# A change to a kernel

A Trainium2 kernel in raw Bass. Each change is traced through the code before it is run; then its result is given, and at the end why.

## The inputs

From the reference program:

~~~python
kernel_name = 'mk_gnn_resnorm_d2_gnn_r8_6d0a05'
~~~

The reference program's inputs, by name, type and shape:

~~~text
x: float32 [50000, 16]
src: int32 [850000]
dst: int32 [850000]
edge_type_6: int32 [850000]
edge_type_8: int32 [850000]
L0_gnn_W: float32 [5, 8, 8]
L0_gnn_Bv: float32 [5, 8]
L1_gnn_W1: float32 [8, 16, 16]
L1_gnn_root1: float32 [16, 16]
L1_gnn_b1: float32 [16]
L1_gnn_W2: float32 [8, 16, 16]
L1_gnn_root2: float32 [16, 16]
L1_gnn_b2: float32 [16]
~~~

## The kernel

This version passes the check below. Parts that the changes do not touch are left out, as marked.

~~~python
import concourse.bass as bass
from concourse import mybir
from contextlib import ExitStack
F32 = mybir.dt.float32
BF16 = mybir.dt.bfloat16
U16 = mybir.dt.uint16
I16 = mybir.dt.int16
I32 = mybir.dt.int32
ALU = mybir.AluOpType
ACT = mybir.ActivationFunctionType
AX = mybir.AxisListType
P = 128
FEAT = 16
NODES1 = 50000
EDGES = 850000
CH = 8
NODES0 = NODES1 // CH
ROW0 = CH * FEAT
TYPES0 = 5
RELS = 8
EPS = 1e-5
TILES = 6656
LISTS = P
PER = TILES // LISTS
COLS = PER * P
LAST_VALID = EDGES - (LISTS - 1) * COLS
FULL_TILES = EDGES // P
WINS = -(-NODES1 // P)
STEPS = 7040
SPAN_BITS = 6
SPAN = 1 << SPAN_BITS
SPANS = STEPS // SPAN
UNIT_BITS = 4
UNIT = 1 << UNIT_BITS
UNITS = SPAN // UNIT
GROUP = 8
GROUPS = STEPS // GROUP
RING = 13
RTILES = RING * SPAN
TURNS = TILES // RTILES
HOLD = -(-(WINS - 1 + SPAN - 1) // SPAN)
ACC_WINS = 400
WINS0 = -(-NODES0 // P)
TAIL0 = NODES0 - (WINS0 - 1) * P
SPAN0 = 32
RING0 = 4
RTILES0 = RING0 * SPAN0
BLOCKS0 = TILES // SPAN0
PER_ROUND = 8
TILE_ROUNDS = BLOCKS0 // PER_ROUND
ROUNDS = -(-(FULL_TILES + WINS0) // (SPAN0 * PER_ROUND))
GATES = 220
PARTS = 8
EARLY = 8
TPW = 7
SETS = WINS0 // TPW
CHUNK = TPW * CH
LAST_UNIT = FULL_TILES + 1 - (TILES - UNIT)
UNITS0 = SPAN0 // UNIT
assert 0 < LAST_UNIT <= UNIT and ROUNDS * PER_ROUND * UNITS0 <= SPANS * UNITS
assert TILES == TURNS * RTILES and TILES * P >= EDGES and STEPS >= FULL_TILES + WINS
assert STEPS - (WINS - 1) <= TILES and ACC_WINS >= WINS - 1 + GROUP and WINS0 == SETS * TPW
assert ROUNDS * PER_ROUND <= GATES and HOLD + 1 < RING and RING0 >= 3
class Steps:
    def __init__(self, eng, sem, done=0):
        self.eng, self.sem, self.n, self.done = eng, sem, 0, done
    def __call__(self, ins):
        ins.then_inc(self.sem, 1)
        self.n += 1
    def wait(self):
        self.eng.wait_ge(self.sem, self.done + self.n)
class Scope:
    def __init__(self, nc, ctx, prefix):
        self.nc, self.ctx, self.prefix = nc, ctx, prefix
        self.sems = []
        ctx.callback(self.clear)
    def clear(self):
        if self.sems:
            self.nc.clear_and_free_semaphores(self.sems)
            self.nc.all_engine_barrier()
    def sb(self, name, shape, dt=F32):
        return self.ctx.enter_context(self.nc.sbuf_tensor(f"{self.prefix}_{name}", shape, dt))
    def ps(self, name, shape):
        return self.ctx.enter_context(self.nc.psum_tensor(f"{self.prefix}_{name}", shape, F32))
    def sem(self, name):
        self.sems.append(self.nc.alloc_semaphore(name=f"{self.prefix}_{name}"))
        return self.sems[-1]
    def block(self):
        return self.ctx.enter_context(self.nc.Block())
def fetch(pool, out, table, idx, count, landed):
    for j in range(count):
        pool.indirect_dma_start(out=out[:, j, :], out_offset=None, in_=table,
                                in_offset=bass.IndirectOffsetOnAxis(ap=idx[:, j:j + 1], axis=0)).then_inc(landed, 16)
def load_x(eng, env, x_sb, landed):
    eng.dma_start(x_sb[:, 0:WINS0 - 1, :], env.x[0:(WINS0 - 1) * P * CH, :]
                  .rearrange("(t n o) b -> n t (o b)", n=P, o=CH)).then_inc(landed, 16)
    eng.dma_start(x_sb[0:TAIL0, WINS0 - 1, :], env.x[(WINS0 - 1) * P * CH:NODES1, :]
                  .rearrange("(n o) b -> n (o b)", o=CH)).then_inc(landed, 16)
LIST_PARTS = ((0, 112), (112, 127))
def load_list(eng, to, frm, landed):
    for a, z in LIST_PARTS:
        eng.dma_start(to[a:z, :], frm[a * COLS:z * COLS].rearrange("(p c) -> p c", c=COLS)).then_inc(landed, 16)
    eng.dma_start(to[LISTS - 1:LISTS, 0:LAST_VALID],
                  frm[(LISTS - 1) * COLS:EDGES].rearrange("(p c) -> p c", p=1)).then_inc(landed, 16)
def stage_edges(nc, env):
    width = TYPES0 * ROW0
    with ExitStack() as ctx:
        s = Scope(nc, ctx, "ed")
        src = s.sb("src", [P, COLS], I32)
        typ6 = s.sb("typ6", [P, COLS], I32)
        typ8 = s.sb("typ8", [P, COLS], I32)
        flat = s.sb("flat", [P, COLS])
        x_sb = s.sb("x_sb", [P, WINS0, ROW0])
        mix = s.sb("mix", [P, width])
        rep = s.sb("rep", [P, TYPES0 * CH])
        lane = s.sb("lane", [P, FEAT])
        bias_in = s.sb("bias_in", [3, TYPES0 * CH])
        bias_rest = s.sb("bias_rest", [3, 2, TYPES0 * CH])
        bias_part = s.sb("bias_part", [3, 3, TYPES0 * CH], BF16)
        bias_row = s.sb("bias_row", [3, width], BF16)
        one_row = s.sb("one_row", [3, P], BF16)
        ones = s.sb("ones", [P, P])
        x_turned = s.sb("x_turned", [P, 2, P])
        out = s.sb("out", [P, 2, width])
        last_i = s.sb("last_i", [P, PER], I32)
        last_w = s.sb("last_w", [P, PER])
        win_id = s.sb("win_id", [P, WINS])
# ... lines 128 to 136 left out
        slot0_i = s.sb("slot0_i", [P, SPAN], I32)
        step_v = s.sb("step_v", [P, SPAN], I16)
        step_v0 = s.sb("step_v0", [P, SPAN], I16)
        first_w = s.sb("first_w", [P, SPAN // GROUP], I32)
        first_w0 = s.sb("first_w0", [P, SPAN // GROUP], I32)
        gate_w = s.sb("gate_w", [P, 2], I32)
        need = s.sb("need", [P, UNITS], I32)
        got = s.sb("got", [P, 2, SPAN // PARTS, P], I32)
        pad = s.sb("pad", [16, (TILES * P - EDGES) // 16], I32)
# ... lines 146 to 148 left out
        bend_ps = wide_ps[0][:, :, :].rearrange("p a b -> p (a b)")
        small_in, x_in, last_in, src_in, type6_in, type8_in, dst_stored, padded, iotas = map(s.sem, (
            "small_in", "x_in", "last_in", "src_in", "type6_in", "type8_in", "dst_stored", "padded", "iotas"))
        mix_ready, turned, back, multiplied, read_out, step = map(s.sem, (
            "mix_ready", "turned", "back", "multiplied", "read_out", "step"))
        below_ready, bend_ready, steps_ready, tables_ready, tables_out, tables_back = map(s.sem, (
            "below_ready", "bend_ready", "steps_ready", "tables_ready", "tables_out", "tables_back"))
        got_in, got_ready, got_turned, got_used = [s.sem(f"got_in{b}") for b in range(PARTS)], s.sem("got_ready"), s.sem(
            "got_turned"), s.sem("got_used")
        idx0_ready, idx1_ready, wide_turned, wide_read, idx_out = map(s.sem, (
            "idx0_ready", "idx1_ready", "wide_turned", "wide_read", "idx_out"))
        stored = [s.sem(f"stored{b}") for b in range(2)]
        block = s.block()
        table0 = env.table0.rearrange("(n r) f -> n (r f)", n=NODES0)
# ... lines 163 to 165 left out
        def _(sp):
            sp.wait_ge(padded, 1)
            strided = env.dst[0:FULL_TILES * P].rearrange("(t q) -> t q", q=P)[:, P - 1:P]
            for a, z in LIST_PARTS:
                sp.dma_start(last_i[a:z, :], strided[a * PER:z * PER, :].rearrange("(p k) q -> p (k q)", k=PER)
                             ).then_inc(last_in, 16)
            left = FULL_TILES - (LISTS - 1) * PER
            sp.dma_start(last_i[LISTS - 1:LISTS, 0:left], strided[(LISTS - 1) * PER:, :].rearrange(
                "(p k) q -> p (k q)", k=left)).then_inc(last_in, 16)
            sp.wait_ge(padded, 2)
            load_x(sp, env, x_sb, x_in)
            sp.dma_start(env.dst_d[0:EDGES].rearrange("(a b) -> a b", a=2000),
                         env.dst.rearrange("(a b) -> a b", a=2000)).then_inc(dst_stored, 16)
            sp.dma_start(env.dst_d[EDGES:].rearrange("(a b) -> a b", a=16), pad[:, :]).then_inc(dst_stored, 16)
            sp.dma_start(env.gate_t[0:1, 0:BLOCKS0], env.dst[0:(BLOCKS0 - 1) * SPAN0 * P + 1]
                         [0::SPAN0 * P].rearrange("(a k) -> a k", a=1)).then_inc(dst_stored, 16)
            sp.wait_ge(padded, 5)
            load_list(sp, src, env.src, src_in)
            load_list(sp, typ6, env.type6, type6_in)
            load_list(sp, typ8, env.type8, type8_in)
            for t in range(WINS0):
                rows = TAIL0 if t == WINS0 - 1 else P
                sp.wait_ge(read_out, t + 1)
                sp.dma_start(table0[t * P:t * P + rows, :], out[0:rows, t % 2, :]).then_inc(stored[t % 2], 16)
            sp.wait_ge(tables_ready, 1)
            for to, frm in ((env.step_d, step_v), (env.step0_d, step_v0)):
                sp.dma_start(to.rearrange("(p j) -> p j", j=SPAN), frm[0:SPANS, :]).then_inc(tables_out, 16)
            for to, frm in ((env.first_d, first_w), (env.first0_d, first_w0)):
                sp.dma_start(to.rearrange("(p j) -> p j", j=SPAN // GROUP), frm[0:SPANS, :]).then_inc(tables_out, 16)
            sp.dma_start(env.gate_d.rearrange("(p j) -> p j", j=2), gate_w[0:SPANS, :]).then_inc(tables_out, 16)
            sp.dma_start(env.need_d.rearrange("(p j) -> p j", j=UNITS), need[0:SPANS, :]).then_inc(tables_out, 16)
            sp.wait_ge(tables_out, 96)
            for to, frm in ((env.steps, env.step_d), (env.steps0, env.step0_d), (env.firsts, env.first_d),
                            (env.firsts0, env.first0_d), (env.gate_w, env.gate_d), (env.needs, env.need_d)):
                sp.dma_start(to[:, :], frm.rearrange("(a k) -> a k", a=1)).then_inc(tables_back, 16)
            sp.wait_ge(wide_read, batches)
            sp.dma_start(env.idx0_d, typ6[:, :]).then_inc(idx_out, 16)
            sp.wait_ge(wide_read, 2 * batches)
            sp.dma_start(env.idx1_d, typ8[:, :]).then_inc(idx_out, 16)
            sp.wait_ge(idx_out, 32)
            sp.wait_ge(tables_back, 96)
            sp.wait_ge(dst_stored, 48)
            for b in range(2):
                sp.wait_ge(stored[b], 16 * ((WINS0 + 1 - b) // 2))
        @block.gpsimd
        def _(pool):
            nc.gpsimd.iota(win_id[:, :], pattern=[[1, WINS]], base=0, channel_multiplier=0,
                           allow_small_or_imprecise_dtypes=True).then_inc(iotas, 1)
            nc.gpsimd.iota(step_id[:, :], pattern=[[1, SPAN]], base=0, channel_multiplier=SPAN,
                           allow_small_or_imprecise_dtypes=True).then_inc(iotas, 1)
            nc.gpsimd.iota(env.lane_id[:, :], pattern=[[1, P]], base=0, channel_multiplier=0,
                           allow_small_or_imprecise_dtypes=True).then_inc(iotas, 1)
            nc.gpsimd.iota(env.rel_id[:, :], pattern=[[1, RELS]], base=0, channel_multiplier=0,
                           allow_small_or_imprecise_dtypes=True).then_inc(iotas, 1)
            pool.wait_ge(steps_ready, 1)
            pool.wait_ge(dst_stored, 48)
            rows = env.dst_d.rearrange("(t q) -> t q", q=P)
            for b in range(PARTS):
                if b > 1:
                    pool.wait_ge(got_turned, (b - 1) * part // 4)
                fetch(pool, got[0:SPANS, b % 2], rows, step_i[0:SPANS, b * part:(b + 1) * part], part, got_in[b])
        @block.scalar
        def _(act):
            for i in range(CH):
                act.dma_start(rep[i * FEAT:(i + 1) * FEAT, :],
                              env.w0[i:i + 1, :].to_broadcast([FEAT, TYPES0 * CH])).then_inc(small_in, 16)
            act.dma_start(bias_in[:, :], env.b0.rearrange("(a t) o -> a (t o)", a=1).to_broadcast([3, TYPES0 * CH])).then_inc(small_in, 16)
            act.dma_start(env.ident[:, :], env.eye).then_inc(small_in, 16)
            def table_rows(a, z):
                for t in range(a, z):
                    act.wait_ge(turned, t + 1)
                    if t > 1:
                        act.wait_ge(multiplied, t - 1)
                    nc.scalar.copy(x_turned[:, t % 2, :], turn_ps[t % 2][:, 0:P]).then_inc(back, 1)
                    if t > a:
                        read(t - 1)
                read(z - 1)
            def read(t):
                act.wait_ge(multiplied, t + 1)
                if t > 1:
                    act.wait_ge(stored[t % 2], 16 * (t // 2))
                nc.scalar.copy(out[:, t % 2, 0:512], mul_ps[t % 2][:, 0, :])
                nc.scalar.copy(out[:, t % 2, 512:width], mul_ps[t % 2][:, 1, 0:width - 512]).then_inc(read_out, 1)
            def turned_lists(to, done, a, z):
                view = to[:, :].rearrange("q (p k) -> q k p", k=PER)
                for n in range(a, z):
                    act.wait_ge(wide_turned, done + n + 1)
                    nc.scalar.copy(view[:, 4 * n:4 * n + 4, :], wide_ps[n % 2][:, :, :]).then_inc(wide_read, 1)
            by_step = env.local[:, :].rearrange("e (p j) -> e j p", j=SPAN)
            def local_slots(b):
                for n in range(b * part // 4, (b + 1) * part // 4):
                    act.wait_ge(got_turned, n + 1)
                    nc.scalar.copy(by_step[:, 4 * n:4 * n + 4, :], turn_ps[n % 2][:, :].rearrange(
                        "e (j p) -> e j p", j=4)[:, :, 0:SPANS]).then_inc(got_used, 1)
            table_rows(0, EARLY)
            table_rows(EARLY, WINS0)
            act.wait_ge(idx0_ready, 1)
            local_slots(0)
            local_slots(1)
            turned_lists(typ6, 0, 0, 6)
            local_slots(2)
            turned_lists(typ6, 0, 6, batches)
            for b in range(3, PARTS):
                local_slots(b)
            act.wait_ge(idx1_ready, 1)
            turned_lists(typ8, batches, 0, batches)
        @block.tensor
        def _(pe):
            pe.wait_ge(small_in, 16 * (CH + 2))
            pe.wait_ge(mix_ready, 1)
            pe.wait_ge(x_in, 32)
            def turn(t):
                if t > 1:
                    pe.wait_ge(back, t - 1)
                nc.tensor.transpose(turn_ps[t % 2][:, 0:P], x_sb[:, t, :], env.ident[:, :]).then_inc(turned, 1)
            def table_rows(a, z):
                turn(a)
                for t in range(a, z):
                    if t + 1 < z:
                        turn(t + 1)
                    pe.wait_ge(back, t + 1)
                    if t > 1:
                        pe.wait_ge(read_out, t - 1)
                    for k, (c, d) in enumerate(((0, 512), (512, width))):
                        nc.tensor.matmul(mul_ps[t % 2][:, k, 0:d - c], x_turned[:, t % 2, :], mix[:, c:d],
                                         start=True, stop=False)
                        last = nc.tensor.matmul(mul_ps[t % 2][:, k, 0:d - c], one_row[:, :], bias_row[:, c:d],
                                                start=False, stop=True)
                    last.then_inc(multiplied, 1)
            def turn_lists(ready, done, a, z):
                pe.wait_ge(ready, 1)
                for n in range(a, z):
                    if done + n > 1:
                        pe.wait_ge(wide_read, done + n - 1)
                    for j in range(4):
                        k = 4 * n + j
                        last = nc.tensor.transpose(wide_ps[n % 2][:, j, :], flat[:, k * P:(k + 1) * P], env.ident[:, :])
                    last.then_inc(wide_turned, 1)
            def local_slots(b):
                pe.wait_ge(got_ready, b + 1)
                for n in range(b * part // 4, (b + 1) * part // 4):
                    if n > 1:
                        pe.wait_ge(got_used, n - 1)
                    for j in range(4):
                        k = (4 * n + j) % part
                        last = nc.tensor.transpose(turn_ps[n % 2][:, j * P:j * P + SPANS],
                                                   got[0:SPANS, b % 2, k, :].bitcast(F32), env.ident[0:SPANS, 0:SPANS])
                    last.then_inc(got_turned, 1)
            table_rows(0, EARLY)
            pe.wait_ge(below_ready, 1)
            nc.tensor.matmul(bend_ps[:, 0:WINS], ones[:, :], below[:, :], start=True, stop=True
                             ).then_inc(bend_ready, 1)
            table_rows(EARLY, WINS0)
            pe.wait_ge(back, WINS0)
            local_slots(0)
            local_slots(1)
            pe.wait_ge(steps_ready, 1)
            turn_lists(idx0_ready, 0, 0, 6)
            local_slots(2)
            turn_lists(idx0_ready, 0, 6, batches)
            for b in range(3, PARTS):
                local_slots(b)
            turn_lists(idx1_ready, batches, 0, batches)
# ... lines 329 to 447 left out
def stage_sum0(nc, env):
    with ExitStack() as ctx:
        s = Scope(nc, ctx, "s0")
        rows = s.sb("rows", [P, RTILES0, ROW0])
# ... lines 452 to 456 left out
        start, free, hot_ready, multiplied, added = map(s.sem, ("start", "free", "hot_ready", "multiplied", "added"))
        idx_in = [s.sem(f"idx_in{b}") for b in range(RING0)]
        landed = [[s.sem(f"landed{b}_{u}") for u in range(UNITS0)] for b in range(RING0)]
        claimed, arrived = s.sem("claimed"), s.sem("arrived")
        block = s.block()
        per = SPAN0 // GROUP
        def each_block(eng, gate, limit, rounds, body):
            def load(k):
                return eng.value_load(gate[0:1, bass.ds(k, 1)])
# ... lines 466 to 473 left out
        def _(sp):
            def body(b, turn, k):
                sp.wait_ge(free, k + 1)
                sp.dma_start(idx[:, b, :], env.idx0_d[:, bass.ds(k * SPAN0, SPAN0)]).then_inc(idx_in[b], 16)
            each_block(sp, env.gate_t, NODES0, TILE_ROUNDS, body)
        @block.gpsimd
        def _(pool):
            pool.wait_ge(start, 1)
            def body(b, turn, k):
                pool.wait_ge(idx_in[b], (turn + 1) * 16)
                pool.sem_inc(claimed, 1)
                for u in range(UNITS0):
                    at = b * SPAN0 + u * UNIT
                    fetch(pool, rows[:, at:at + UNIT], env.table0, idx[:, b, u * UNIT:(u + 1) * UNIT], UNIT,
                          landed[b][u])
            each_block(pool, env.gate_t, NODES0, TILE_ROUNDS, body)
        @block.scalar
        def _(act):
            def body(b, turn, k):
                for u in range(UNITS0):
                    act.wait_ge(landed[b][u], (turn + 1) * (16 * UNIT))
                    act.sem_inc(arrived, 1)
            each_block(act, env.gate_t, NODES0, TILE_ROUNDS, body)
            act.sem_inc(arrived, BLOCKS0 * UNITS0)
        @block.tensor
        def _(pe):
            pe.wait_ge(start, 1)
            pe.sem_inc(free, 2)
            def body(b, turn, k):
                for g in range(per):
                    if g % (UNIT // GROUP) == 0:
                        need = pe.value_load(env.needs[0:1, bass.ds(k * UNITS0 + g // (UNIT // GROUP), 1)],
                                             min_val=1, max_val=BLOCKS0 * UNITS0)
                        pe.wait_ge(arrived, need)
                    _, where = nc.values_load_multi_w_load_instructions(
                        env.steps0[0:1, bass.ds(k * SPAN0 + g * GROUP, GROUP)], engines=[pe.engine],
                        min_val=0, max_val=RTILES0 * GROUP - 1)
                    pe.wait_ge(hot_ready, k * per + g + 1)
                    pe.wait_ge(added, k * per + g + 1)
                    for c in range(2):
                        nc.tensor.matmul(ps[g % 2][:, c * 512:(c + 1) * 512], zero[:, 0:P], zero[:, :],
                                         start=True, stop=False, skip_group_check=True)
                    for j, v in enumerate(where):
                        last = nc.tensor.matmul(ps[g % 2][:, bass.ds((v % GROUP) * ROW0, ROW0)], hot[:, g % 2, j, :],
                                                rows[:, bass.ds(v // GROUP, 1), :].rearrange("e a f -> e (a f)"),
                                                start=False, stop=True, skip_group_check=True)
                    last.then_inc(multiplied, 1)
                pe.sem_inc(free, 1)
            each_block(pe, env.gate_w, WINS0, ROUNDS, body)
        @block.vector
        def _(dve):
            nc.vector.memset(zero[:, :], 0.0)
            nc.vector.memset(env.acc0[:, :, :], 0.0)
            nc.vector.tensor_copy(iota_ps[:, 0:P], env.lane_id[:, :])
            nc.vector.memset(rows[:, :, :], 0.0).then_inc(start, 1)
            dve.wait_ge(start, 1)
            dve.sem_inc(added, 2)
            def body(b, turn, k):
                def add(g):
                    first = dve.value_load(env.firsts0[0:1, bass.ds(k * per + g, 1)], min_val=0, max_val=WINS0)
                    at = env.acc0[:, bass.ds(first, GROUP), :]
                    dve.wait_ge(multiplied, k * per + g + 1)
                    dve.wait_ge(added, k * per + g + 2)
                    nc.vector.tensor_tensor(at, at, ps[g % 2][:, :].rearrange("n (w f) -> n w f", f=ROW0),
                                            ALU.add).then_inc(added, 1)
                for g in range(per):
                    if g > 1:
                        add(g - 2)
                    local = env.local[:, bass.ds(k * SPAN0 + g * GROUP, GROUP)]
                    nc.vector.tensor_tensor(hot[:, g % 2, :, :], iota_ps[:, 0:P].unsqueeze(1).to_broadcast(
                        [P, GROUP, P]), local.unsqueeze(2).to_broadcast([P, GROUP, P]), ALU.is_equal
                        ).then_inc(hot_ready, 1)
                add(per - 2)
                add(per - 1)
            each_block(dve, env.gate_w, WINS0, ROUNDS, body)
# ... lines 549 to 567 left out
class Table:
    def __init__(self, nc, env, s, values, weights, table, root_d, root_sb, by_window):
        self.nc, self.env, self.values = nc, env, values
        self.root_d, self.root_sb, self.by_window = root_d, root_sb, by_window
# ... lines 572 to 585 left out
        self.stored = [s.sem(f"stored{b}") for b in range(2)]
    def load_weights(self, eng):
        for i in range(CH):
            eng.dma_start(self.rep[i * FEAT:(i + 1) * FEAT, 0:RELS * FEAT].rearrange("b (r c) -> b r c", c=FEAT),
                          self.w.rearrange("r b c -> b r c")).then_inc(self.weights_in, 16)
            eng.dma_start(self.rep[i * FEAT:(i + 1) * FEAT, RELS * FEAT:], self.root).then_inc(self.weights_in, 16)
    def make_mix(self, dve):
        nc, st = self.nc, Steps(dve, self.mix_step)
# ... lines 594 to 609 left out
        def turn(t):
            if t > 1:
                pe.wait_ge(self.back, t - 1)
            nc.tensor.transpose(self.turn_ps[t % 2][:, 0:P], self.values[:, t, :],
                                self.env.ident[:, :]).then_inc(self.turned, 1)
# ... lines 615 to 626 left out
    def act(self, act):
        nc = self.nc
        def turn_back(t):
            act.wait_ge(self.turned, t + 1)
            if t > 1:
                act.wait_ge(self.multiplied, t - 1)
            nc.scalar.copy(self.x_turned[:, t % 2, :], self.turn_ps[t % 2][:, 0:P]).then_inc(self.back, 1)
        turn_back(0)
        for t in range(WINS0):
            if t + 1 < WINS0:
                turn_back(t + 1)
            act.wait_ge(self.multiplied, t + 1)
            if t > 1:
                act.wait_ge(self.stored[t % 2], (t // 2) * self.per_tile())
            nc.scalar.copy(self.out[:, t % 2, 0:512], self.mul_ps[t % 2][:, 0, :]).then_inc(self.read_out, 1)
# ... lines 642 to 650 left out
    def per_tile(self):
        return 16 if self.root_d is None else 32
    def sp(self, sp):
        for t in range(WINS0):
            rows = TAIL0 if t == WINS0 - 1 and not self.by_window else P
            sp.wait_ge(self.read_out, t + 1)
            sp.wait_ge(self.read_rest, t + 1)
            at = slice(t * P * CH, t * P * CH + rows * CH)
            pattern = "(o n) c -> n o c" if self.by_window else "(n o) c -> n o c"
            sp.dma_start(self.flat[at, :].rearrange(pattern, o=CH), self.out[0:rows, t % 2, 0:self.width]
                         .rearrange("n (o c) -> n o c", o=CH)).then_inc(self.stored[t % 2], 16)
            if self.root_d is not None:
                at = slice(t * P * CH, (t + 1) * P * CH)
                sp.dma_start(self.root_d[at, :].rearrange("(n o) c -> n (o c)", o=CH),
                             self.out[:, t % 2, self.width:]).then_inc(self.stored[t % 2], 16)
        for b in range(2):
            sp.wait_ge(self.stored[b], self.per_tile() * ((WINS0 + 1 - b) // 2))
def stage_x1(nc, env, weights, table):
    slots = WINS0 * CH
    with ExitStack() as ctx:
# ... lines 671 to 679 left out
        def _(sp):
            sp.wait_ge(zeroed, 1)
            load_x(sp, env, x_sb, loaded)
            tb.load_weights(sp)
            sp.wait_ge(x1_ready, 1)
            sp.dma_start(env.x1_d.rearrange("(t n o) b -> n t (o b)", n=P, o=CH), x_sb[:, :, :]).then_inc(x1_stored, 16)
            tb.sp(sp)
            sp.wait_ge(x1_stored, 16)
        @block.scalar
        def _(act):
            act.wait_ge(var_ready, 1)
            nc.scalar.activation(var[:, :], var[:, :], ACT.Sqrt).then_inc(rooted, 1)
            tb.act(act)
        @block.tensor
        def _(pe):
            tb.pe(pe)
        @block.vector
        def _(dve):
            st = Steps(dve, step)
            nc.vector.memset(x_sb[:, WINS0 - 1, :], 0.0).then_inc(zeroed, 1)
            tb.make_mix(dve)
            dve.wait_ge(loaded, 32)
            layer0 = env.acc0[:, 0:WINS0, :]
            st(nc.vector.tensor_tensor(x_sb[:, :, :], x_sb[:, :, :], layer0, ALU.add))
            st.wait()
            def root():
                dve.sem_inc(var_ready, 1)
                dve.wait_ge(rooted, 1)
            layer_norm(nc, st, x_sb[:, :, :].rearrange("p t (o b) -> p (t o) b", b=FEAT),
                       layer0.rearrange("p t (o b) -> p (t o) b", b=FEAT), mean[:, :], var[:, :], slots, root)
            dve.sem_inc(x1_ready, 1)
            dve.sem_inc(tb.values_ready, 1)
            tb.dve(dve)
class Norm:
    def __init__(self, nc, env, s, ps, hot):
        self.nc, self.env = nc, env
        s = Scope(nc, s.ctx, s.prefix + "n")
        self.count = env.big0
# ... lines 718 to 735 left out
        self.before = s.sb("before", [P, 1], I32)
        self.after = s.sb("after", [P, 1], I32)
# ... lines 738 to 747 left out
        (self.padded, self.type_in, self.dst_in, self.summed, self.wide_ready, self.wide_turned, self.turned,
         self.rows_ready, self.returned, self.step, self.norm_ready, self.list_turned, self.list_read,
         self.keep_ready, self.keep_out, self.keep_read, self.keep_back) = map(s.sem, (
             "padded", "type_in", "dst_in", "summed", "wide_ready", "wide_turned", "turned", "rows_ready", "returned",
             "nstep", "norm_ready", "list_turned", "list_read", "keep_ready", "keep_out", "keep_read", "keep_back"))
        self.batches = PER // 4
    def sp(self, sp):
        env = self.env
        sp.wait_ge(self.padded, 1)
        sp.dma_start(self.count[:, :].bitcast(I32), env.dst_d.rearrange("(p c) -> p c", c=COLS)
                     ).then_inc(self.dst_in, 16)
        sp.dma_start(self.before[1:P, :], env.dst_d[0:(P - 1) * COLS].rearrange("(p c) -> p c", c=COLS)
                     [:, COLS - 1:COLS]).then_inc(self.dst_in, 16)
        sp.dma_start(self.after[0:P - 1, :], env.dst_d[COLS:P * COLS].rearrange("(p c) -> p c", c=COLS)
                     [:, 0:1]).then_inc(self.dst_in, 16)
        load_list(sp, self.norm[:, :].bitcast(I32), env.type8, self.type_in)
    def pe(self, pe):
        nc, ident = self.nc, self.env.ident
        pe.wait_ge(self.keep_ready, 1)
        for n, starts in enumerate(self.keep_sets):
            if n:
                pe.wait_ge(self.keep_read, n)
            for j, a in enumerate(starts):
                last = nc.tensor.transpose(self.keep_turn_ps[:, j * P:(j + 1) * P], self.keep[:, a:a + P],
                                           self.ident[:, :])
            last.then_inc(self.keep_out, 1)
            pe.wait_ge(self.keep_read, n + 1)
            for j, a in enumerate(starts):
                last = nc.tensor.transpose(self.keep_ps[:, a:a + P], self.keep_turned[:, j * P:(j + 1) * P],
                                           self.ident[:, :])
# ... lines 778 to 796 left out
    def act(self, act):
        for n, starts in enumerate(self.keep_sets):
            act.wait_ge(self.keep_out, n + 1)
            if n:
                act.wait_ge(self.keep_back, n)
            width = len(starts) * P
            self.nc.scalar.copy(self.keep_turned[:, 0:width], self.keep_turn_ps[:, 0:width]).then_inc(self.keep_read, 1)
        view = self.env.big0[:, :].rearrange("q (p k) -> q k p", k=PER)
        for n in range(self.batches):
            act.wait_ge(self.list_turned, n + 1)
            self.nc.scalar.copy(view[:, 4 * n:4 * n + 4, :], self.turn_ps[n % 2]).then_inc(self.list_read, 1)
    def dve(self, dve):
        nc, env = self.nc, self.env
# ... lines 810 to 812 left out
        nc.vector.memset(self.norm[:, :].bitcast(I32)[:, LAST_VALID:], 0).then_inc(self.padded, 1)
        dst = self.count[:, :].bitcast(I32)
        typ = self.norm[:, :].bitcast(I32)
        st(nc.vector.tensor_copy(self.ident[:, :], env.ident[:, :]))
# ... lines 817 to 821 left out
        st.wait()
        dve.sem_inc(self.keep_ready, 1)
        st(nc.vector.tensor_tensor(self.flag[:, 0:1], dst[:, 0:1], self.before[:, :], ALU.is_equal))
        st(nc.vector.tensor_tensor(self.flag[:, 1:2], dst[:, 0:1], dst[:, COLS - 1:COLS], ALU.is_equal))
        first = self.carry_col(st, dst, 0)
        last = self.carry_col(st, dst, 1)
        st(nc.vector.memset(self.carry_in[:, :, :], 0.0))
# ... lines 829 to 832 left out
        for j in range(2):
            st(nc.vector.tensor_copy(self.wide[:, j, :], self.flag[:, j:j + 1].to_broadcast([P, P])))
        for seg, col in ((self.in_first, first), (self.in_last, last)):
            st(nc.vector.tensor_scalar(seg, dst, col, -float(2 * RELS), ALU.is_equal, ALU.mult))
        st.wait()
        dve.sem_inc(self.wide_ready, 1)
        dve.wait_ge(self.type_in, 48)
        st(nc.vector.tensor_copy(self.rel, typ))
# ... lines 841 to 844 left out
        for r in range(RELS):
            for j, seg in enumerate((self.in_first, self.in_last)):
                st(nc.vector.tensor_scalar(self.junk, seg, float(r - 2 * RELS), 0.0, ALU.is_equal, ALU.add,
                                           accum_out=self.ends[:, j, r:r + 1]))
# ... lines 849 to 855 left out
        st.wait()
        dve.sem_inc(self.summed, 1)
        dve.wait_ge(self.turned, 2)
        cont = self.cont_row[0:RELS, 1:P]
# ... lines 860 to 870 left out
        st.wait()
        dve.sem_inc(self.rows_ready, 1)
        dve.wait_ge(self.returned, 2)
        st(nc.vector.tensor_copy(self.start[:, :, :], self.start_ps[:, :, :]))
        st.wait()
        count = self.count
        dve.wait_ge(self.keep_back, len(self.keep_sets))
        for r in range(RELS):
            st(nc.vector.tensor_scalar(self.mine, self.rel, float(r), None, ALU.is_equal))
            st.wait()
            st(nc.vector.tensor_tensor_scan(count[:, :], self.keep_ps[:, 0:COLS], self.mine, self.start[:, 0, r:r + 1],
                                            ALU.mult, ALU.add))
            st.wait()
            st(nc.vector.tensor_tensor_scan(count[:, ::-1], self.keep_ps[:, COLS:0:-1], count[:, ::-1],
                                            self.start[:, 1, r:r + 1], ALU.mult, ALU.max))
            st.wait()
            st(nc.vector.copy_predicated(self.norm[:, :], self.mine.bitcast(U16), count[:, :]))
            st.wait()
        st(nc.vector.tensor_scalar_max(self.norm[:, :], self.norm[:, :], 1.0))
        st.wait()
        st(nc.vector.reciprocal(self.norm[:, :], self.norm[:, :]))
        st.wait()
        dve.sem_inc(self.norm_ready, 1)
    def carry_col(self, st, dst, j):
        col = self.start[:, j, 0:1]
        at = 0 if j == 0 else COLS - 1
        st(self.nc.vector.tensor_copy(col, dst[:, at:at + 1]))
        return col
def stage_layer(nc, env, name, table, bias, first_layer):
    with ExitStack() as ctx:
        s = Scope(nc, ctx, name)
        rows = s.sb("rows", [P, RTILES, FEAT])
        idx = s.sb("idx", [P, RING, SPAN], I32)
        hot = s.sb("hot", [P, 2, GROUP, P])
        zero = s.sb("zero", [1, P], BF16)
        bias_in = s.sb("bias_in", [P, FEAT])
        ps = s.ps("ps", [P, 8 * 512])
        free, claimed, started, hot_ready, multiplied, added, scaled, root_in, other_in, bias_added = map(
            s.sem, ("free", "claimed", "started", "hot_ready", "multiplied", "added", "scaled",
                    "root_in", "other_in", "bias_added"))
        idx_in = [s.sem(f"idx_in{b}") for b in range(RING)]
        landed = [[s.sem(f"landed{b}_{u}") for u in range(UNITS)] for b in range(RING)]
        norm = Norm(nc, env, s, ps, hot) if first_layer else None
        sums = [ps[:, b * 512:b * 512 + GROUP * FEAT] for b in range(2)]
        lane_ps = ps[:, 2 * 512:2 * 512 + P]
        acc, root = env.acc, env.root
        per = SPAN // GROUP
        by_node = lambda d: d.rearrange("(w n) f -> n w f", n=P)
        block = s.block()
        @block.sync
        def _(sp):
            for b in range(RING):
                sp.dma_start(idx[:, b, :], env.idx1_d[:, b * SPAN:(b + 1) * SPAN]).then_inc(idx_in[b], 16)
            if norm:
                norm.sp(sp)
            sp.dma_start(bias_in[:, :], bias.rearrange("(a c) -> a c", a=1).to_broadcast([P, FEAT])
                         ).then_inc(root_in, 16)
            sp.wait_ge(started, 1)
            if first_layer:
                sp.dma_start(root, by_node(env.root1_d)).then_inc(root_in, 16)
            else:
                sp.dma_start(env.x1, by_node(env.x1_d)).then_inc(other_in, 16)
            with sp.Fori(0, TURNS - 1) as i:
                for b in range(RING):
                    for u in range(UNITS):
                        sp.wait_ge(landed[b][u], (i + 1) * (16 * UNIT))
                    sp.dma_start(idx[:, b, :], env.idx1_d[:, bass.ds((i + 1) * RTILES + b * SPAN, SPAN)]
                                 ).then_inc(idx_in[b], 16)
            if not first_layer:
                sp.wait_ge(other_in, 16)
        @block.gpsimd
        def _(pool):
            pool.sem_inc(free, RING)
            def gather(i, b, last_unit):
                pool.wait_ge(idx_in[b], (i + 1) * 16)
                pool.wait_ge(free, i * RING + b + 1)
                pool.sem_inc(claimed, 1)
                for u in range(UNITS):
                    at = b * SPAN + u * UNIT
                    fetch(pool, rows[:, at:at + UNIT], table, idx[:, b, u * UNIT:(u + 1) * UNIT],
                          last_unit if u == UNITS - 1 else UNIT, landed[b][u])
            with pool.Fori(0, TURNS - 1) as i:
                for b in range(RING):
                    gather(i, b, UNIT)
            for b in range(RING):
                gather(TURNS - 1, b, UNIT if b < RING - 1 else LAST_UNIT)
        @block.scalar
        def _(act):
            if norm:
                norm.act(act)
                act.wait_ge(norm.list_read, norm.batches)
            def scale(i, b, u, count):
                act.wait_ge(landed[b][u], i * (16 * UNIT) + 16 * count)
                for j in range(u * UNIT, u * UNIT + count):
                    at = rows[:, b * SPAN + j, :]
                    last = nc.scalar.activation(at, at, ACT.Copy,
                                                scale=env.big0[:, bass.ds((i * RING + b) * SPAN + j, 1)])
                last.then_inc(scaled, 1)
            with act.Fori(0, TURNS - 1) as i:
                for b in range(RING):
                    for u in range(UNITS):
                        scale(i, b, u, UNIT)
            for b in range(RING):
                for u in range(UNITS):
                    scale(TURNS - 1, b, u, LAST_UNIT if b == RING - 1 and u == UNITS - 1 else UNIT)
        @block.tensor
        def _(pe):
            if norm:
                norm.pe(pe)
            pe.wait_ge(started, 1)
            def span(m):
                for g in range(per):
                    if g % (UNIT // GROUP) == 0:
                        need = pe.value_load(env.needs[0:1, bass.ds(m * UNITS + g // (UNIT // GROUP), 1)],
                                             min_val=1, max_val=TURNS * RING * UNITS)
                        pe.wait_ge(scaled, need)
                    _, where = nc.values_load_multi_w_load_instructions(
                        env.steps[0:1, bass.ds(m * SPAN + g * GROUP, GROUP)], engines=[pe.engine],
                        min_val=0, max_val=RTILES * GROUP - 1)
                    pe.wait_ge(hot_ready, m * per + g + 1)
                    pe.wait_ge(added, m * per + g + 1)
                    nc.tensor.matmul(sums[g % 2], zero[:, :], zero[:, :], start=True, stop=False,
                                     skip_group_check=True)
                    for j, v in enumerate(where):
                        last = nc.tensor.matmul(sums[g % 2][:, bass.ds((v % GROUP) * FEAT, FEAT)], hot[:, g % 2, j, :],
                                                rows[:, bass.ds(v // GROUP, 1), :].rearrange("e a f -> e (a f)"),
                                                start=False, stop=True, skip_group_check=True)
                    last.then_inc(multiplied, 1)
            with pe.Fori(0, HOLD) as m:
                span(m)
            with pe.Fori(HOLD, SPANS) as m:
                span(m)
                pe.sem_inc(free, 1)
        @block.vector
        def _(dve):
            if norm:
                norm.dve(dve)
                dve.wait_ge(norm.list_read, norm.batches)
            nc.vector.memset(zero[:, :], 0.0)
            nc.vector.memset(acc[:, :, :], 0.0)
            nc.vector.tensor_copy(lane_ps, env.lane_id[:, :]).then_inc(started, 1)
            dve.wait_ge(started, 1)
            dve.sem_inc(added, 2)
            def span(m):
                def add(g):
                    first = dve.value_load(env.firsts[0:1, bass.ds(m * per + g, 1)], min_val=0, max_val=WINS - 1)
                    at = acc[:, bass.ds(first, GROUP), :]
                    dve.wait_ge(multiplied, m * per + g + 1)
                    dve.wait_ge(added, m * per + g + 2)
                    nc.vector.tensor_tensor(at, at, sums[g % 2].rearrange("n (w f) -> n w f", f=FEAT), ALU.add
                                            ).then_inc(added, 1)
                for g in range(per):
                    if g > 1:
                        add(g - 2)
                    local = env.local[:, bass.ds(m * SPAN + g * GROUP, GROUP)]
                    nc.vector.tensor_tensor(hot[:, g % 2, :, :], lane_ps.unsqueeze(1).to_broadcast([P, GROUP, P]),
                                            local.unsqueeze(2).to_broadcast([P, GROUP, P]), ALU.is_equal
                                            ).then_inc(hot_ready, 1)
                add(per - 2)
                add(per - 1)
            with dve.Fori(0, SPANS) as m:
                span(m)
            dve.wait_ge(root_in, 32 if first_layer else 16)
            nc.vector.tensor_tensor(root, root, bias_in[:, :].unsqueeze(1).to_broadcast([P, CH * WINS0, FEAT]),
                                    ALU.add).then_inc(bias_added, 1)
            dve.wait_ge(bias_added, 1)
            dve.wait_ge(added, GROUPS + 2)
            nodes = acc[:, 0:CH * WINS0, :]
            nc.vector.tensor_tensor(nodes, nodes, root, ALU.add).then_inc(bias_added, 1)
            dve.wait_ge(bias_added, 2)
            if first_layer:
                nc.vector.tensor_scalar(nodes, nodes, 0.0, None, ALU.max).then_inc(bias_added, 1)
                dve.wait_ge(bias_added, 3)
def stage_middle(nc, env, weights, table):
    with ExitStack() as ctx:
        s = Scope(nc, ctx, "mid")
        values = env.acc[:, 0:CH * WINS0, :].rearrange("n (t o) f -> n t (o f)", o=CH)
        root = env.root.rearrange("n (t o) f -> n t (o f)", o=CH)
        tb = Table(nc, env, s, values, weights, table, None, root, True)
        block = s.block()
        @block.sync
        def _(sp):
            tb.load_weights(sp)
            tb.sp(sp)
        @block.scalar
        def _(act):
            tb.act(act)
        @block.tensor
        def _(pe):
            tb.pe(pe)
        @block.vector
        def _(dve):
            tb.make_mix(dve)
            dve.sem_inc(tb.values_ready, 1)
            tb.dve(dve)
def stage_output(nc, env):
    with ExitStack() as ctx:
# ... lines 1068 to 1070 left out
        stat2 = s.sb("stat2", [P, CHUNK])
        step, asked, answered, finished, stored = map(s.sem, ("step", "asked", "answered", "finished", "stored"))
        block = s.block()
        @block.sync
        def _(sp):
            for c in range(TPW):
                sp.wait_ge(finished, c + 1)
                a, z = c * CHUNK, min((c + 1) * CHUNK, WINS - 1)
                sp.dma_start(env.out[a * P:z * P, :].rearrange("(w n) f -> n w f", n=P), env.acc[:, a:z, :]
                             ).then_inc(stored, 16)
            rest = NODES1 - (WINS - 1) * P
            sp.dma_start(env.out[(WINS - 1) * P:NODES1, :], env.acc[0:rest, WINS - 1, :]).then_inc(stored, 16)
            sp.wait_ge(stored, 16 * (TPW + 1))
        @block.scalar
        def _(act):
            for c in range(TPW):
                here = env.acc[:, c * CHUNK:(c + 1) * CHUNK, :]
                act.wait_ge(asked, c * 3 + 1)
                nc.scalar.activation(big[:, :, :], here, ACT.Exp).then_inc(answered, 1)
                act.wait_ge(asked, c * 3 + 2)
                nc.scalar.activation(stat1[:, :], stat1[:, :], ACT.Ln).then_inc(answered, 1)
                act.wait_ge(asked, c * 3 + 3)
                nc.scalar.activation(stat2[:, :], stat2[:, :], ACT.Sqrt).then_inc(answered, 1)
        @block.vector
        def _(dve):
            st = Steps(dve, step)
            stat = lambda v: v.unsqueeze(2).to_broadcast([P, CHUNK, FEAT])
            for c in range(TPW):
                here = env.acc[:, c * CHUNK:(c + 1) * CHUNK, :]
                x1 = env.x1[:, c * CHUNK:(c + 1) * CHUNK, :]
                def ask(n):
                    dve.sem_inc(asked, 1)
                    dve.wait_ge(answered, c * 3 + n)
                st(nc.vector.tensor_reduce(stat1[:, :], here, AX.X, ALU.max))
                st.wait()
                st(nc.vector.tensor_tensor(here, here, stat(stat1[:, :]), ALU.subtract))
                st.wait()
                ask(1)
                st(nc.vector.tensor_reduce(stat1[:, :], big[:, :, :], AX.X, ALU.add))
                st.wait()
                ask(2)
                st(nc.vector.tensor_tensor(here, here, stat(stat1[:, :]), ALU.subtract))
                st.wait()
                st(nc.vector.tensor_tensor(here, here, x1, ALU.add))
                st.wait()
                layer_norm(nc, st, here, big[:, :, :], stat1[:, :], stat2[:, :], CHUNK, lambda: ask(3))
                dve.sem_inc(finished, 1)
class Env:
    pass
def gnn_layers(nc, x, src, dst, type6, type8, w0, b0, w1, root1, bias1, w2, root2, bias2, eye, out):
    env = Env()
    env.x, env.src, env.dst, env.type6, env.type8, env.eye, env.out = x, src, dst, type6, type8, eye, out
    env.w0, env.b0 = w0, b0
    dram = lambda name, shape, dt=F32: nc.dram_tensor(name, shape, dt, kind="Internal").ap()
    env.dst_d = dram("dst_d", (TILES * P,), I32)
    env.idx0_d = dram("idx0_d", (P, TILES), I32)
    env.idx1_d = dram("idx1_d", (P, TILES), I32)
    env.step_d = dram("step_d", (STEPS,), I16)
    env.step0_d = dram("step0_d", (STEPS,), I16)
    env.first_d = dram("first_d", (GROUPS,), I32)
    env.first0_d = dram("first0_d", (GROUPS,), I32)
    env.gate_d = dram("gate_d", (GATES,), I32)
    env.need_d = dram("need_d", (SPANS * UNITS,), I32)
    env.table0 = dram("table0", (NODES0 * TYPES0, ROW0))
    nodes = WINS0 * CH * P
    table1 = dram("table1", (NODES1 * RELS, FEAT))
    table2 = dram("table2", (nodes * RELS, FEAT))
    env.root1_d = dram("root1_d", (nodes, FEAT))
    env.x1_d = dram("x1_d", (nodes, FEAT))
    with ExitStack() as ctx:
        ctx.enter_context(nc.allow_non_contiguous_dma(reason="single columns of the edge list; nodes by window"))
        s = Scope(nc, ctx, "all")
        env.ident = s.sb("ident", [P, P])
        env.lane_id = s.sb("lane_id", [P, P])
        env.rel_id = s.sb("rel_id", [P, RELS])
        env.local = s.sb("local", [P, STEPS], BF16)
        env.steps = s.sb("steps", [1, STEPS], I16)
        env.firsts = s.sb("firsts", [1, GROUPS], I32)
        env.needs = s.sb("needs", [1, SPANS * UNITS], I32)
        with ExitStack() as early:
            e = Scope(nc, early, "early")
            env.steps0 = e.sb("steps0", [1, STEPS], I16)
            env.firsts0 = e.sb("firsts0", [1, GROUPS], I32)
            env.gate_w = e.sb("gate_w", [1, GATES], I32)
            env.gate_t = e.sb("gate_t", [1, GATES], I32)
            stage_edges(nc, env)
            env.acc0 = e.sb("acc0", [P, WINS0 + GROUP, ROW0])
            stage_sum0(nc, env)
            stage_x1(nc, env, (w1, root1), table1)
        env.big0 = s.sb("big0", [P, COLS])
        env.big1 = s.sb("big1", [P, COLS])
        env.big2 = s.sb("big2", [P, COLS])
        env.big3 = s.sb("big3", [P, COLS + 8])
        env.acc = env.big1[:, 0:ACC_WINS * FEAT].rearrange("n (w f) -> n w f", f=FEAT)
        env.root = env.big2[:, 0:CH * WINS0 * FEAT].rearrange("n (w f) -> n w f", f=FEAT)
        env.x1 = env.big3[:, 0:CH * WINS0 * FEAT].rearrange("n (w f) -> n w f", f=FEAT)
        stage_layer(nc, env, "l1", table1, bias1, True)
        stage_middle(nc, env, (w2, root2), table2)
        stage_layer(nc, env, "l2", table2, bias2, False)
        stage_output(nc, env)
def kernel(**inputs):
    import numpy as _np
    import concourse.bacc as _bacc
    from concourse import mybir as _mybir
    from concourse.bass_utils import run_bass_kernel_spmd as _run
    nc = _bacc.Bacc("TRN2", target_bir_lowering=False, num_devices=1)
    names = ["x", "src", "dst", "edge_type_6", "edge_type_8", "L0_gnn_W", "L0_gnn_Bv", "L1_gnn_W1",
             "L1_gnn_root1", "L1_gnn_b1", "L1_gnn_W2", "L1_gnn_root2", "L1_gnn_b2", "eye"]
    arrays, args = {}, []
    for name in names:
        a = _np.eye(P, dtype=_np.float32) if name == "eye" else _np.asarray(inputs[name])
        if name == "L0_gnn_W":
            a = a.transpose(2, 0, 1).reshape(CH, TYPES0 * CH)
        a = _np.ascontiguousarray(a)
        arrays[f"in_{name}_dram"] = a
        args.append(nc.dram_tensor(f"in_{name}_dram", a.shape, _mybir.dt.from_np(a.dtype), kind="ExternalInput").ap())
    args.append(nc.dram_tensor("out_0_dram", (NODES1, FEAT), _mybir.dt.float32, kind="ExternalOutput").ap())
# ... lines 1188 to 1191 left out
~~~

## The check

Each version is built for the chip and then run in the instruction-level simulator with its race detector on. The run must end, and the outputs must be finite and agree with the reference within bounds. A version can fail by a data race, a semaphore race, a deadlock, NaN or inf, wrong values, a read of memory that it has not written, or a refusal by the build. The simulator fills memory that was never written with NaN and refuses most reads of bytes that still belong to an earlier tile. The race detector takes semaphore waits and drains, with what follows from them, as order. Queue order serves between TensorE's matmuls and transposes, except in the row-tile case below; on another engine it does not order a compute instruction's write after an earlier compute instruction's read, whatever the distance. It also counts as data races, when nothing orders them, two engines on one PSUM bank and 32-partition quadrant, reads included; two matmuls from different row tiles of one tiling mode into one bank and quadrant; and two Pool instructions in which different Q7 cores both read or both write the same 16 partitions, the cores being counted from each operand's start partition. A wait on an engine's compute instruction covers its earlier compute instructions. Most reads of SBUF or PSUM bytes last written under another tensor's name are refused, padding included.

## Change 1, to the kernel above

~~~diff
--- before.py
+++ after.py
@@ -56,6 +56,9 @@
 SETS = WINS0 // TPW
 CHUNK = TPW * CH
 LAST_UNIT = FULL_TILES + 1 - (TILES - UNIT)
+SP_TILE = SPAN - 1
+BY_HAND = 1
+LOADED = 16
 UNITS0 = SPAN0 // UNIT
 assert 0 < LAST_UNIT <= UNIT and ROUNDS * PER_ROUND * UNITS0 <= SPANS * UNITS
 assert TILES == TURNS * RTILES and TILES * P >= EDGES and STEPS >= FULL_TILES + WINS
@@ -91,6 +94,11 @@
     for j in range(count):
         pool.indirect_dma_start(out=out[:, j, :], out_offset=None, in_=table,
                                 in_offset=bass.IndirectOffsetOnAxis(ap=idx[:, j:j + 1], axis=0)).then_inc(landed, 16)
+def fetch_rows(eng, nc, out, table, numbers, a, z, landed):
+    for n in range(a, z, LOADED):
+        _, nums = nc.values_load_multi_w_load_instructions(numbers[:, n:n + LOADED], engines=[eng.engine])
+        for j, v in enumerate(nums):
+            eng.dma_start(out[n + j:n + j + 1, :], table[bass.ds(v, 1), :]).then_inc(landed, 16)
 def load_x(eng, env, x_sb, landed):
     eng.dma_start(x_sb[:, 0:WINS0 - 1, :], env.x[0:(WINS0 - 1) * P * CH, :]
                   .rearrange("(t n o) b -> n t (o b)", n=P, o=CH)).then_inc(landed, 16)
@@ -909,6 +917,9 @@
             s.sem, ("free", "claimed", "started", "hot_ready", "multiplied", "added", "scaled",
                     "root_in", "other_in", "bias_added"))
         idx_in = [s.sem(f"idx_in{b}") for b in range(RING)]
+        nums_in = [s.sem(f"nums_in{b}") for b in range(RING)]
+        sp_rows = [s.sem(f"sp_rows{b}") for b in range(RING)]
+        sp_claimed = s.sem("sp_claimed")
         landed = [[s.sem(f"landed{b}_{u}") for u in range(UNITS)] for b in range(RING)]
         norm = Norm(nc, env, s, ps, hot) if first_layer else None
         sums = [ps[:, b * 512:b * 512 + GROUP * FEAT] for b in range(2)]
@@ -919,8 +930,18 @@
         block = s.block()
         @block.sync
         def _(sp):
+            def load_nums(first, b):
+                sp.dma_start(env.sp_nums[:, b, :], env.idx1_d[:, bass.ds(first + b * SPAN + SP_TILE, 1)]
+                             .rearrange("e a -> a e")).then_inc(nums_in[b], 16)
+            def gather(i, b):
+                sp.wait_ge(nums_in[b], (i + 1) * 16)
+                sp.sem_inc(sp_claimed, 1)
+                sp.wait_ge(free, i * RING + b + 1)
+                sp.sem_inc(sp_claimed, 1)
+                fetch_rows(sp, nc, rows[:, b * SPAN + SP_TILE, :], table, env.sp_nums[:, b, :], 0, P, sp_rows[b])
             for b in range(RING):
                 sp.dma_start(idx[:, b, :], env.idx1_d[:, b * SPAN:(b + 1) * SPAN]).then_inc(idx_in[b], 16)
+                load_nums(0, b)
             if norm:
                 norm.sp(sp)
             sp.dma_start(bias_in[:, :], bias.rearrange("(a c) -> a c", a=1).to_broadcast([P, FEAT])
@@ -932,10 +953,15 @@
                 sp.dma_start(env.x1, by_node(env.x1_d)).then_inc(other_in, 16)
             with sp.Fori(0, TURNS - 1) as i:
                 for b in range(RING):
-                    for u in range(UNITS):
-                        sp.wait_ge(landed[b][u], (i + 1) * (16 * UNIT))
+                    gather(i, b)
+                    sp.wait_ge(scaled, (i * RING + b + 1) * UNITS)
+                    sp.sem_inc(sp_claimed, 1)
                     sp.dma_start(idx[:, b, :], env.idx1_d[:, bass.ds((i + 1) * RTILES + b * SPAN, SPAN)]
                                  ).then_inc(idx_in[b], 16)
+                    load_nums((i + 1) * RTILES, b)
+            for b in range(RING - 1):
+                gather(TURNS - 1, b)
+            sp.wait_ge(nums_in[RING - 1], TURNS * 16)
             if not first_layer:
                 sp.wait_ge(other_in, 16)
         @block.gpsimd
@@ -951,16 +977,22 @@
                           last_unit if u == UNITS - 1 else UNIT, landed[b][u])
             with pool.Fori(0, TURNS - 1) as i:
                 for b in range(RING):
-                    gather(i, b, UNIT)
+                    gather(i, b, UNIT - BY_HAND)
             for b in range(RING):
-                gather(TURNS - 1, b, UNIT if b < RING - 1 else LAST_UNIT)
+                gather(TURNS - 1, b, UNIT - BY_HAND if b < RING - 1 else LAST_UNIT)
         @block.scalar
         def _(act):
             if norm:
                 norm.act(act)
                 act.wait_ge(norm.list_read, norm.batches)
             def scale(i, b, u, count):
-                act.wait_ge(landed[b][u], i * (16 * UNIT) + 16 * count)
+                by_hand = BY_HAND if u == UNITS - 1 and count == UNIT else 0
+                if u < UNITS - 1:
+                    act.wait_ge(landed[b][u], i * (16 * UNIT) + 16 * count)
+                else:
+                    act.wait_ge(landed[b][u], i * (16 * (UNIT - BY_HAND)) + 16 * (count - by_hand))
+                if by_hand:
+                    act.wait_ge(sp_rows[b], (i + 1) * (16 * P))
                 for j in range(u * UNIT, u * UNIT + count):
                     at = rows[:, b * SPAN + j, :]
                     last = nc.scalar.activation(at, at, ACT.Copy,
@@ -1144,7 +1176,10 @@
         env.lane_id = s.sb("lane_id", [P, P])
         env.rel_id = s.sb("rel_id", [P, RELS])
         env.local = s.sb("local", [P, STEPS], BF16)
-        env.steps = s.sb("steps", [1, STEPS], I16)
+        env.tables = s.sb("tables", [2, STEPS], I16)
+        env.steps = env.tables[0:1, :]
+        numbers = env.tables[:, :].bitcast(I32)
+        env.sp_nums = numbers[1:2, 0:RING * P].rearrange("a (b e) -> a b e", e=P)
         env.firsts = s.sb("firsts", [1, GROUPS], I32)
         env.needs = s.sb("needs", [1, SPANS * UNITS], I32)
         with ExitStack() as early:
~~~

### Trace

1. Hunks in order.
- Constants SP_TILE = 63, BY_HAND = 1, LOADED = 16.
- `fetch_rows`: 16 register loads, then 16 row DMAs, each +16 on a given semaphore.
- `stage_layer` semaphores: `nums_in` (13), `sp_rows` (13), `sp_claimed`.
- SP block: `load_nums` writes `env.sp_nums`; `gather` writes `rows[:, b*64+63, :]`; the reload of `idx` waits on `scaled` instead of `landed`; a tail of 12 gathers and a wait on `nums_in[12]`.
- Pool: the last unit of a span fetches 15 tiles.
- Act: new thresholds on `landed[b][3]`, and a wait on `sp_rows[b]`.
- `gnn_layers`: `env.steps` becomes row 0 of `tables` [2, 7040] I16; `sp_nums` is row 1 seen as I32.

2. Constants. FULL_TILES = 6640, so LAST_UNIT = 6640+1-6640 = 1. RTILES = 832, TURNS = 8, SPANS = 110, WINS = 391, HOLD = ceil(453/64) = 8. The tiles left to SP are 64q+63 for q = 0..102. The largest is 6591, below 6640, so every index there belongs to a real edge and lies inside both tables. Tile 6655 (q = 103) is fetched by nobody. Was it fetched before? No: there the passing code fetches only LAST_UNIT = 1 tile of the last unit.

3. Number storage. One row of `tables` is 14080 bytes, or 3520 I32 words; `sp_nums` takes 13*128 = 1664 of them. Sharing with `steps` is by partition: row 0 for steps, row 1 for numbers, so the bytes are disjoint. Both views are of the tensor `tables`, so no read crosses a tensor name. Bytes per partition stay at 14080, since a second row costs no free-dimension space. `tables_back` still fills row 0 through `to[:, :]`.

4. `load_nums`. The source `idx1_d[:, ds(...,1)]` is [128,1], turned into [1,128] with a DRAM step of 6656 words; the destination is [1,128] in one partition. Non-contiguous access is allowed for the whole kernel. That is 128 four-byte runs, far below 65,535 descriptors per engine. `idx1_d` is complete, because `stage_edges` waits `idx_out` 32. The columns for i = 0 and b = 0 are 63; for i+1 = 1, 832+63; for i+1 = 7 and b = 12, 5824+768+63 = 6655, in bounds.

5. Could the register loads read before the numbers land? `sp.wait_ge(nums_in[b], (i + 1) * 16)` precedes them on SP: 16 in turn 0, 64 in turn 3, 128 in turn 7. Each DMA gives the full 16, and the next load into the same slot is issued only after that turn's wait, so no two loads share the count. The Trainium skill's warning about two DMAs in flight on one semaphore does not bite here. For b = 12 in turn 7 no gather takes place, but `sp.wait_ge(nums_in[RING - 1], TURNS * 16)` = 128 drains the load.

6. Could the next `load_nums` overwrite numbers still being read? Between them stands `sp.wait_ge(scaled, (i * RING + b + 1) * UNITS)`. That needs Act's fourth `scaled` of span q, which follows `act.wait_ge(sp_rows[b], (i + 1) * (16 * P))`, met by row DMAs whose addresses come from those registers. The chain load, DMA, `sp_rows`, Act, `scaled`, SP is complete.

7. `sp_rows` counts. A gather makes 8 chunks of 16 DMAs, 128*16 = 2048. Act waits 2048 in turn 0, 8192 in turn 3, 16384 in turn 7 for b < 12. For b = 12 the last wait is 14336, in turn 6. Turn i+1's DMAs on slot b are issued after SP has seen `scaled` of turn i, so the full count is reached by one set only. The Trainium skill gives no semaphore ceiling against which 16384 could be tested.

8. `landed` counts. Units 0..2: i*256+256, as issued. Unit 3: pool posts 15*16 = 240 a turn; Act waits i*240 + 16*(16-1) = 240 in turn 0, 960 in turn 3, 1920 in turn 7. For the last unit of all, count = 1 and `by_hand` = 0: 7*240+16 = 1696, and pool posts 7*240+16. Equal.

9. Removed block: the four `landed` waits before reloading `idx[:, b]`. Their job was to hold the reload until the indirect DMAs had read the slot. Act waits for all four units of span q before the fourth `scaled`, and SP waits for 4(q+1), so the order survives transitively. `landed` of the next turn is posted after `idx_in`, which comes later still.

10. Overwriting `rows` while TensorE reads. SP waits `free >= q+1`, the same threshold as pool. For q = 13 it is 14: 13 from pool plus one after span 8. Span q-13 is last read at most 7 spans later, in q-6; the increment comes after q-5. Act's in-place scaling of the old tile was already seen by SP through `scaled`. Can different increments meet SP's first waits? TensorE's increments depend on `scaled`, hence on pool's gathers, hence on pool's initial 13, so pool's increment is always earlier.

11. Is there a cycle? SP serialises: gather q, `scaled` through q, gather q+1. `scaled` of q needs pool's gather q and SP's gather q; both need at most TensorE span q-5. That span consumes tiles of spans up to q-5, scaled earlier. Pool at q+13 needs SP's reload after q, while q itself needs nothing later. In turn 7 the gathers for b = 0..11 are present, matching Act's twelve waits. In layer one SP waits `started`, which VectorE reaches through `norm`; `norm.sp` is issued before that wait, and the norm lines printed wait on none of the new semaphores.

12. Budgets and legality. Layer one holds 10+13+52+17+27 = 119 semaphores beside the few outside it, under the 256 on the core, of which some are reserved. A row DMA is [1,16] F32 to [1,16] F32, plain, on SP, so HWDGE without a cast. Writes by pool and SP go to different tile columns. Register loads from partition 1, 16 at a time and without `min_val`/`max_val`, are a builder question: no printed line refuses them, and the Trainium skill does not say.

13. Weighing. Parts of `Norm` and `kernel` are left out, but the increments that meet the waits on the new semaphores are printed. The riskiest new access is the rewrite of `sp_nums` (and of `idx`) behind register loads and gathers; `sp.wait_ge(scaled, ...)` closes it through Act's waits on `landed` and `sp_rows`. The row writes are closed by `free`. What remains is the builder's handling of the unbounded loads. The forecast is a pass.

Verdict before the run: it passes the check (chance of passing: 75 in 100).

### Result

The version passed the check. It also gave the right result on a Trainium2 chip.

## Why change 1 passed

A near version failed with a semaphore race:

~~~text
SemaphoreRace: Pool (I-47158) clears semaphore 135:l1_nums_in12 from 128 to 0 but is not ordered after these increments of it, which may then land after it:
  SP (I-19964) (incremented it to 128)
~~~

From that version to this one:

~~~diff
--- before.py
+++ after.py
@@ -936,4 +936,5 @@
             def gather(i, b):
                 sp.wait_ge(nums_in[b], (i + 1) * 16)
+                sp.sem_inc(sp_claimed, 1)
                 sp.wait_ge(free, i * RING + b + 1)
                 sp.sem_inc(sp_claimed, 1)
@@ -961,4 +962,5 @@
             for b in range(RING - 1):
                 gather(TURNS - 1, b)
+            sp.wait_ge(nums_in[RING - 1], TURNS * 16)
             if not first_layer:
                 sp.wait_ge(other_in, 16)
~~~

The easiest break is the end of slot 12 on SP. `load_nums(0, b)` and the seven trips of the `Fori` load that slot eight times, so `nums_in[12]` ends at 8 * 16 = 128. Its numbers are consumed only in turns 0 to 6: the tail is `for b in range(RING - 1)`, because tile 6655 is past the edges. The highest wait inside `gather` for that slot is therefore 112, and nothing there covers the eighth load.

`sp.wait_ge(nums_in[RING - 1], TURNS * 16)` waits for 128. The near version lacks that line, and the message fits: Pool clears `l1_nums_in12` from 128 to 0, unordered after the SP increment to 128. The other twelve slots are read in turn 7, after a wait for 128.

The rule comes from the message: a clear must be ordered after the increments made before it, which may otherwise land after it. The Trainium skill's DMA page supplies the ground: only the full count shows that a DMA has landed, so having issued it does not order its increment before the clear.

Rewriting `sp_nums` and `idx` within the loop is held by `sp.wait_ge(scaled, (i * RING + b + 1) * UNITS)`, behind Act's waits on `landed` and `sp_rows`. What the near version would do on a chip is not run.

The trace in hindsight. The forecast was right. Step 5 decided it: it saw that slot 12 has no gather in turn 7 and that the wait for 128 drains its last load, which is what the near version's message confirms. Step 12 left open whether the builder takes register loads from partition 1 without bounds; the pass settles that for this kernel, and the chip run gave the right result. Step 11's freedom from a cycle in layer one rested partly on unprinted parts of `Norm`; the run ended, so no deadlock arose there.

To carry over. When a prefetch ring loads a slot for a turn whose consumer is skipped, compare the number of DMAs on that slot's semaphore with the highest value waited for, and find a wait that covers the last one before the semaphore is cleared.
